# A change to a kernel

A Trainium2 kernel in raw Bass. Each change is traced through the code before it is run; then its result is given, and at the end why.

## The inputs

From the reference program:

~~~python
kernel_name = 'mk_gnn_preln_d2_gnn_r8_91cdb6'
~~~

The reference program's inputs, by name, type and shape:

~~~text
x: float32 [6250, 128]
src: int32 [206250]
dst: int32 [206250]
edge_attr_50: float32 [206250, 50]
edge_type_3: int32 [206250]
node_type_3: int32 [6250]
L0_gnn_emb_table: float32 [3, 128]
L0_gnn_W: float32 [3, 128, 128]
L0_gnn_att_src: float32 [3, 128]
L0_gnn_att_dst: float32 [3, 128]
L0_gnn_bias: float32 [3, 128]
L1_gnn_fW1: float32 [50, 128]
L1_gnn_fb1: float32 [128]
L1_gnn_fW2: float32 [128, 128]
L1_gnn_fb2: float32 [128]
L1_gnn_dW: float32 [128, 128]
L1_gnn_db: float32 [128]
L1_gnn_uW1: float32 [128, 128]
L1_gnn_ub1: float32 [128]
L1_gnn_uW2: float32 [128, 128]
L1_gnn_ub2: float32 [128]
~~~

## The kernel

This version passes the check below. Parts that the changes do not touch are left out, as marked.

~~~python
import numpy as np
import concourse.bass as bass
from concourse import mybir
from contextlib import ExitStack
N, D, NT, RBF = 6250, 128, 3, 50
E = 206250
P = 128
CH = 6
UE = CH * P
SL = 6
NU = -(-E // (UE * SL)) * SL
TURNS = NU // SL
EP = NU * UE
W = 32
KEYS = NT * W
G = 7
TILES = -(-N // P)
GROUPS = TILES // G
GN = G * P
NP = TILES * P
NW = NP + W
PASSES = NP // W
ROW = 132
TQ = NU // 3
SLOPE = 0.2
EPS = 1e-5
BIG = 1e30
# ... lines 28 to 30 left out
ALU, ACT, AX = mybir.AluOpType, mybir.ActivationFunctionType, mybir.AxisListType
def gather(eng, out, table, idx, done):
    eng.indirect_dma_start(out=out, out_offset=None, in_=table[:, :],
                           in_offset=bass.IndirectOffsetOnAxis(ap=idx, axis=0)).then_inc(done, 16)
class Held:
    def __init__(self, nc, ctx):
        sb = lambda name, shape, dt=fp32: ctx.enter_context(nc.sbuf_tensor(name, shape, dt))
# ... lines 38 to 42 left out
        self.slope = c[:, 3 * P:4 * P]
        self.iota = c[:, 4 * P:4 * P + KEYS]
        self.kind = c[:, 4 * P + KEYS:]
        self.rows_w = sb("rows_w", [P, NT, 64])
# ... lines 47 to 55 left out
def constants():
    c = np.zeros((P, 4 * P + KEYS + 1), np.float32)
    c[:, 0:P] = np.eye(P)
    c[:, P:2 * P] = 1
    c[32, 2 * P:3 * P] = -1
    c[:, 3 * P:4 * P] = SLOPE
    c[:, 4 * P:4 * P + KEYS] = np.arange(KEYS)
    c[:, 4 * P + KEYS] = np.arange(P)
    return c
def node_groups(body):
    def run(eng):
        body(0, 0, True)
        with eng.Fori(0, (GROUPS - 1) // 2) as i:
            body(2 * i + 1, 1, False)
            body(2 * i + 2, 0, False)
    return run
def prepare(nc, h, a, acc, state, typ, table):
    with ExitStack() as ctx:
        sb = lambda name, shape, dt=fp32: ctx.enter_context(nc.sbuf_tensor("pr_" + name, shape, dt))
        pb = lambda name, n=1024: ctx.enter_context(nc.psum_tensor("pr_" + name, [P, n], fp32))
        sem = lambda name: ctx.enter_context(nc.semaphore("pr_" + name))
# ... lines 77 to 93 left out
        def _(sp):
            def types(g):
                sp.dma_start(nt_i[:, :], a["node_type_3"][0:1, bass.ds(g * GN, GN)].to_broadcast([3, GN])).then_inc(nt_in, 16)
            sp.dma_start(x[:, 0, :, :], a["x"][0, :, :, :]).then_inc(x_in[0], 16)
            types(0)
# ... lines 99 to 128 left out
            def store(g, s, count, first):
                if not first:
                    pool.wait_ge(out_done[1 - s], 16 * count)
                    pool.sem_inc(rows_free[1 - s], 1)
                pool.wait_ge(s_feat, g + 1)
                pool.wait_ge(s_as, g + 1)
                pool.dma_start(table[bass.ds(g * GN, GN), :].rearrange("(t p) r -> p t r", p=P), rows[:, s, :, :]).then_inc(out_done[s], 16)
# ... lines 136 to 141 left out
        def _(pe):
            def embeddings(g):
                pe.wait_ge(s_onehot, g + 1)
                for t in range(G):
                    last = nc.tensor.matmul(ps_e[:, t * P:(t + 1) * P], nt1h[:, t * P:(t + 1) * P], emb[:, :], start=True, stop=True)
                last.then_inc(s_emb, 1)
            def turn(g, s):
                pe.wait_ge(s_feat, g + 1)
                for t in range(G):
                    last = nc.tensor.transpose(ps_x[:, t * P:(t + 1) * P], rows[:, s, t, 0:D], h.ident)
                last.then_inc(s_turn, 1)
            def scores(g, first):
                pe.wait_ge(s_xt, g + 1)
                if not first:
                    pe.wait_ge(s_as, g)
                for t in range(G):
                    last = nc.tensor.matmul(ps_s[:, 8 + NT * t:8 + NT * t + NT], xt[:, t * P:(t + 1) * P], score[:, 0:NT], start=True, stop=True)
                last.then_inc(s_scores, 1)
# ... lines 160 to 179 left out
            for k in range(2):
                for q in range(3):
                    last = nc.tensor.matmul(ps_l[:, k * 512 + q * TQ:k * 512 + (q + 1) * TQ],
                                            col[0:TQ, k, q:q + 1].to_broadcast([TQ, P]), h.ident[0:TQ, 0:TQ],
                                            start=True, stop=True)
            last.then_inc(s_spread, 1)
# ... lines 186 to 197 left out
        def _(act):
            def finish_group(g, s):
                act.wait_ge(s_xt, g + 1)
                nc.scalar.copy(acc[:, :, bass.ds(g * GN, GN)], xt[:, :].unsqueeze(1).to_broadcast([P, NT, GN])).then_inc(s_acc, 1)
                act.wait_ge(s_scores, g + 1)
                nc.scalar.copy(rows[:, s, :, D:D + NT], ps_s[:, 8:8 + NT * G].rearrange("p (t k) -> p t k", k=NT)).then_inc(s_as, 1)
            def group(g, s, first):
                act.wait_ge(s_var, g + 1)
                nc.scalar.activation(dev[:, :], moments[:, :, 1], ACT.Sqrt, bias=eps[:, :]).then_inc(s_dev, 1)
                act.wait_ge(s_shift, g + 1)
                for t in range(G):
                    last = nc.scalar.activation(relu[:, t, :], x[:, s, t, :], ACT.Relu, bias=shift[:, t:t + 1], scale=inv[:, t:t + 1])
                last.then_inc(s_relu, 1)
                if not first:
                    finish_group(g - 1, 1 - s)
# ... lines 213 to 216 left out
        def _(dve):
            def normalised(g, s, count, first):
                dve.wait_ge(s_relu, g + 1)
                dve.wait_ge(s_emb, g + 1)
                dve.wait_ge(rows_free[s], count + 1)
                nc.vector.tensor_tensor(rows[:, s, :, 0:D], relu[:, :, :], ps_e[:, 0:GN].rearrange("p (t f) -> p t f", t=G), ALU.add).then_inc(s_feat, 1)
            def turned(g, first):
                dve.wait_ge(s_turn, g + 1)
                if not first:
                    dve.wait_ge(s_acc, g)
                    dve.wait_ge(s_scores, g)
                nc.vector.tensor_copy(xt[:, :], ps_x[:, 0:GN]).then_inc(s_xt, 1)
            def group(g, s, count, before, first=False):
# ... lines 230 to 247 left out
                nc.vector.scalar_tensor_tensor(out=shift[:, :], in0=moments[:, :, 0], scalar=-1.0, in1=inv[:, :],
                                               op0=ALU.mult, op1=ALU.mult).then_inc(s_shift, 1)
                if before:
                    turned(g - 1, before[-1])
# ... lines 252 to 265 left out
            nc.vector.tensor_copy(h.rows_w[:, :, 0], score[:, NT:2 * NT])
            nc.vector.tensor_tensor(h.rows_w[:, :, 32], score[:, 0:NT], score[:, NT:2 * NT], ALU.add)
            group(1, 1, 0, (0, 0, True))
            dve.wait_ge(s_turned, 1)
# ... lines 270 to 288 left out
            dve.wait_ge(s_steps, 4)
            nc.vector.tensor_scalar(h.narrow[:, :], h.wide[:, :], -1.0, 1.0, ALU.mult, ALU.add)
            nc.vector.tensor_scalar(h.passes[:, :], h.wide[:, :], PASSES - 1.0, 1.0, ALU.mult, ALU.add)
            turned(g, False)
STEPS = 8
def start_pass(nc, dve, h, r, steps, key_ready, begun, rel, typ=None):
    done = [0]
    def link(ins):
        done[0] += 1
        ins.then_inc(steps, 1)
        dve.wait_ge(steps, r * STEPS + done[0])
    link(nc.vector.tensor_tensor(h.base[:, :], h.ubase[:, :], h.narrow[:, :].to_broadcast([P, NU]), ALU.mult))
    link(nc.vector.tensor_tensor(h.base[:, :], h.base[:, :], h.sweep[:, :].to_broadcast([P, NU]), ALU.add))
    nc.vector.tensor_copy(h.base_i[:, :], h.base[:, :])
    link(nc.vector.tensor_tensor(rel, h.dst[:, :, :], h.base[:, :].unsqueeze(2).to_broadcast([P, NU, CH]), ALU.subtract))
    link(nc.vector.scalar_tensor_tensor(out=h.sweep[:, :], in0=h.wide[:, :], scalar=float(W), in1=h.sweep[:, :], op0=ALU.mult, op1=ALU.add))
    link(nc.vector.tensor_scalar(h.key[:, :, :], rel, -0.5, None, ALU.is_gt))
    link(nc.vector.scalar_tensor_tensor(out=h.key[:, :, :], in0=rel, scalar=W - 0.5, in1=h.key[:, :, :], op0=ALU.is_lt, op1=ALU.mult))
    if typ is not None:
        link(nc.vector.scalar_tensor_tensor(out=rel, in0=typ[:, :, :], scalar=float(W), in1=rel, op0=ALU.mult, op1=ALU.add))
    link(nc.vector.scalar_tensor_tensor(out=rel, in0=rel, scalar=1.0, in1=h.key[:, :, :], op0=ALU.add, op1=ALU.mult))
    if typ is None:
        done[0] += 1
        dve.sem_inc(steps, 1)
    assert done[0] == STEPS
    nc.vector.tensor_scalar(h.key[:, :, :], rel, -1.0, None, ALU.add).then_inc(key_ready, 1)
    dve.wait_ge(key_ready, r + 1)
    dve.sem_inc(begun, 1)
def pass_count(eng, h):
    return eng.value_load(h.passes[0:1, 0:1], min_val=1, max_val=PASSES)
def bases(nc, engine, h, first, count):
    return nc.values_load_multi_w_load_instructions(h.base_i[0:1, bass.ds(first, count)], engines=[engine],
                                                    min_val=0, max_val=N,
                                                    skip_runtime_bounds_check_because="a destination is a node, a padding edge's is N")[1]
def turns(eng, body):
    body(0, True)
    with eng.Fori(1, TURNS) as i:
        body(i, False)
def load_indices(sp, a, h, idx, idx_in, gathered, landed, also=lambda r, i, s: None, early=lambda: None):
# ... lines 328 to 331 left out
    with sp.Fori(0, passes) as r:
        with sp.Fori(0, TURNS - 1) as i:
            for s in range(SL):
                also(r, i, s)
                sp.wait_ge(gathered[s % XS], GI * (PER * (r * TURNS + i) + s // XS + 1))
                sp.dma_start(idx[s][:, :], a["src"][bass.ds((i + 1) * SL + s, 1), :, :].rearrange("o p c -> (o p) c")).then_inc(idx_in[s], 16)
        for s in range(SL):
            also(r, TURNS - 1, s)
            sp.wait_ge(gathered[s % XS], GI * (PER * (r * TURNS + TURNS - 1) + s // XS + 1))
            sp.dma_start(idx[s][:, :], a["src"][s, :, :]).then_inc(idx_in[s], 16)
    for s in range(SL):
        sp.wait_ge(idx_in[s], 16 * (passes * TURNS + 1))
    sp.sem_inc(landed, 1)
def gather_units(pool, h, table, xg, width, idx, idx_in, gathered, xg_free, pool_turn):
    with pool.Fori(0, pass_count(pool, h)) as r:
        with pool.Fori(0, TURNS) as i:
            for s in range(SL):
                pool.wait_ge(idx_in[s], 16 * (r * TURNS + i + 1))
                pool.wait_ge(xg_free, (r * TURNS + i) * SL + s + 1)
                pool.sem_inc(pool_turn, 1)
                for c in range(CH):
                    gather(pool, xg[:, s % XS, c, 0:width], table, idx[s][:, c:c + 1], gathered[s % XS])
XS = 6
PER = SL // XS
GI = 16 * CH
def attention_edges(nc, h, a, acc, state, typ, table, den):
    with ExitStack() as ctx:
        sb = lambda name, shape, dt=fp32: ctx.enter_context(nc.sbuf_tensor("ae_" + name, shape, dt))
        pb = lambda name: ctx.enter_context(nc.psum_tensor("ae_" + name, [P, 512], fp32))
        sem = lambda name: ctx.enter_context(nc.semaphore("ae_" + name))
        idx = [sb(f"idx{s}", [P, CH], i32) for s in range(SL)]
        xg = sb("xg", [P, XS, CH, ROW])
        oh3, pick = sb("oh3", [P, CH, NT], bf16), sb("pick", [P, CH, NT])
        sc, sc2 = sb("sc", [P, 2, CH]), sb("sc2", [P, 2, CH])
# ... lines 366 to 373 left out
        ps_t, ps_z = pb("ps_t"), pb("ps_z")
        ps_c, ps_a, ps_d = ([pb(f"ps_{k}{b}") for b in range(2)] for k in "cad")
        idx_in = [sem(f"idx_in{s}") for s in range(SL)]
        gathered = [sem(f"gathered{s}") for s in range(XS)]
        landed, xg_free, pool_turn, steps, key_ready, begun, rise_zero = (
            sem(k) for k in "landed xg_free pool_turn steps key_ready begun rise_zero".split())
# ... lines 380 to 382 left out
        row_ps, row_out, row_max, merged, den_out = (sem(k) for k in "row_ps row_out row_max merged den_out".split())
        row_banks = ps_a, ps_c, ps_d
        block = ctx.enter_context(nc.Block())
        def kv(ap):
            return ap.rearrange("p (t n) -> p t n", t=NT)
        @block.sync
        def _(sp):
            load_indices(sp, a, h, idx, idx_in, gathered, landed)
            sp.wait_ge(merged, 1)
            for t in range(NT):
                sp.dma_start(den[:, t, :], state[64:65, t, 0:NP].rearrange("o (p c) -> o p c", p=P)).then_inc(den_out, 16)
            sp.wait_ge(den_out, 16 * NT)
        @block.gpsimd
        def _(pool):
            gather_units(pool, h, table, xg, ROW, idx, idx_in, gathered, xg_free, pool_turn)
        @block.scalar
        def _(act):
# ... lines 400 to 407 left out
                def exps(n, s):
                    b = s % 2
                    act.wait_ge(s_sub, n)
                    for c in range(CH):
                        nc.scalar.activation(by_chunk[b][:, c, :], by_chunk[b][:, c, :], ACT.Exp, bias=sc2[:, b, c:c + 1])
                    act.wait_ge(s_fall, n)
                    nc.scalar.activation(rescale[:, b, :], ps_d[b][:, KEYS:2 * KEYS], ACT.Exp).then_inc(s_e, 1)
                def turn(i, first):
                    for s in range(SL):
                        n, b = (r * TURNS + i) * SL + s + 1, s % 2
                        if not (first and s < 1):
                            exps(n - 1, (s - 1) % SL)
                        if not (first and s < 2):
                            act.wait_ge(s_sum, n - 2)
                        act.wait_ge(s_dst, n)
                        act.wait_ge(s_score, n)
                        for c in range(CH):
                            last = nc.scalar.activation(by_chunk[b][:, c, :], ps_c[b][:, 0:KEYS], ACT.Relu, bias=sc[:, b, c:c + 1])
                        last.then_inc(s_pre, 1)
# ... lines 427 to 429 left out
        def _(pe):
            pe.sem_inc(xg_free, XS)
            with pe.Fori(0, GROUPS) as g:
                for t in range(NT):
# ... lines 434 to 441 left out
            with pe.Fori(0, pass_count(pe, h)) as r:
                def sums(n, s, chunks):
                    b = s % 2
                    for c in chunks:
                        last = nc.tensor.matmul(ps_a[b][:, 0:KEYS], xg[:, s % XS, c, 0:D], by_chunk[b][:, c, :], start=(c == 0), stop=(c == CH - 1))
                    if CH - 1 in chunks:
                        last.then_inc(xg_free, 1)
                        for c in range(CH):
                            last = nc.tensor.matmul(ps_d[b][64:65, 0:KEYS], h.ones[:, 0:1], by_chunk[b][:, c, :], start=(c == 0), stop=(c == CH - 1))
                        last.then_inc(s_sum, 1)
                def turn(i, first):
                    base = bases(nc, mybir.EngineType.PE, h, i * SL, SL)
                    for s in range(SL):
# ... lines 455 to 460 left out
                        pe.wait_ge(s_highk, n)
                        nc.tensor.matmul(ps_z[0:65, 0:KEYS], high_k[:, :].to_broadcast([KEYS, 65]), h.ident[0:KEYS, 0:KEYS], start=True, stop=False)
                        nc.tensor.matmul(kv(ps_z[0:65, 0:KEYS]), h.ones[0:1, 0:65], state[0:1, :, bass.ds(base[s], W)], start=False, stop=True).then_inc(s_z, 1)
                        if lag1:
# ... lines 465 to 478 left out
        def _(dve):
            nc.vector.memset(rise[:, :, :], 0.0).then_inc(rise_zero, 1)
            with dve.Fori(0, pass_count(dve, h)) as r:
                def look_up(n, s, i, unit, part):
                    b = s % 2
                    if part == "off":
                        keys = h.key[:, bass.ds(unit, 1), :].rearrange("p o c -> p (o c)")
                        nc.vector.tensor_tensor(off[:, s % 3, :, :], h.iota.unsqueeze(1).to_broadcast([P, CH, KEYS]),
                                                keys.unsqueeze(2).to_broadcast([P, CH, KEYS]), ALU.not_equal).then_inc(s_off, 1)
                    elif part == "type":
                        types = typ[:, bass.ds(unit, 1), :].rearrange("p o c -> p (o c)")
                        nc.vector.tensor_tensor(oh3[:, :, :], types.unsqueeze(2).to_broadcast([P, CH, NT]),
                                                h.iota[:, 0:NT].unsqueeze(1).to_broadcast([P, CH, NT]), ALU.is_equal).then_inc(s_oh, 1)
                    elif part == "pick":
                        dve.wait_ge(gathered[s % XS], GI * (PER * (r * TURNS + i) + s // XS + 1))
                        dve.wait_ge(s_oh, n)
                        nc.vector.tensor_tensor(pick[:, :, :], oh3[:, :, :], xg[:, s % XS, :, D:D + NT], ALU.mult).then_inc(s_pick, 1)
                    elif part == "score":
                        dve.wait_ge(s_pick, n)
                        nc.vector.tensor_reduce(out=sc[:, b, :], in_=pick[:, :, :], op=ALU.add, axis=AX.X).then_inc(s_score, 1)
                    else:
                        dve.wait_ge(s_score, n)
                        nc.vector.tensor_scalar(sc2[:, b, :], sc[:, b, :], SLOPE, None, ALU.mult)
                def mask(n, s):
                    dve.wait_ge(s_off, n)
                    dve.wait_ge(s_score, n)
                    nc.vector.scalar_tensor_tensor(out=masked, in0=off[:, s % 3, :, :], scalar=-BIG,
                                                   in1=sc[:, s % 2, :].unsqueeze(2).to_broadcast([P, CH, KEYS]), op0=ALU.mult, op1=ALU.add).then_inc(s_masked, 1)
                def highest(n):
                    dve.wait_ge(s_masked, n)
                    nc.vector.tensor_reduce(out=high[:, :], in_=masked.rearrange("p c k -> p k c"), op=ALU.max, axis=AX.X).then_inc(s_high, 1)
                def highest_key(n):
                    dve.wait_ge(s_turned, n)
                    nc.vector.tensor_reduce(out=high_k[:, :], in_=ps_t[0:KEYS, 0:P], op=ALU.max, axis=AX.X).then_inc(s_highk, 1)
                def raise_max(n, base, part, fresh):
# ... lines 514 to 519 left out
                    elif part == 1:
                        dve.wait_ge(s_top, n)
                        nc.vector.scalar_tensor_tensor(out=rise[32:33, 0, :], in0=ps_z[32:33, 0:KEYS], scalar=SLOPE, in1=top[32:33, :],
                                                       op0=ALU.mult, op1=ALU.max).then_inc(s_new, 1)
                    elif part == 2:
                        dve.wait_ge(s_new, n)
# ... lines 526 to 529 left out
                def less_max(n, s):
                    b = s % 2
                    dve.wait_ge(s_pre, n)
                    dve.wait_ge(s_c, n)
                    nc.vector.scalar_tensor_tensor(out=by_chunk[b], in0=by_chunk[b], scalar=1.0 - SLOPE,
                                                   in1=ps_c[b][:, KEYS:2 * KEYS].unsqueeze(1).to_broadcast([P, CH, KEYS]),
                                                   op0=ALU.mult, op1=ALU.add).then_inc(s_sub, 1)
                def weights(n, s):
                    b = s % 2
                    dve.wait_ge(s_e, n)
                    nc.vector.scalar_tensor_tensor(out=e[:, b, :], in0=off[:, s % 3, :, :].rearrange("p c k -> p (c k)"), scalar=0.0,
                                                   in1=e[:, b, :], op0=ALU.is_equal, op1=ALU.min).then_inc(s_wgt, 1)
                def scale_sums(n, s, base, fresh):
                    win = bass.ds(base, W)
                    if not fresh:
                        dve.wait_ge(s_acc, n - 1)
                    nc.vector.tensor_tensor(acc[:, :, win], acc[:, :, win], kv(rescale[:, s % 2, :]), ALU.mult).then_inc(s_scaled, 1)
                def scale_denominators(n, s, base, fresh):
                    win = bass.ds(base, W)
                    if not fresh:
                        dve.wait_ge(s_den, n - 1)
                    nc.vector.tensor_tensor(state[64:65, :, win], state[64:65, :, win], kv(rescale[64:65, s % 2, :]), ALU.mult).then_inc(s_dscaled, 1)
                def add_sums(n, s, base):
                    b = s % 2
                    win = bass.ds(base, W)
                    dve.wait_ge(s_scaled, n)
                    dve.wait_ge(s_sum, n)
                    nc.vector.tensor_tensor(acc[:, :, win], acc[:, :, win], kv(ps_a[b][:, 0:KEYS]), ALU.add).then_inc(s_acc, 1)
                    dve.wait_ge(s_dscaled, n)
                    nc.vector.tensor_tensor(state[64:65, :, win], state[64:65, :, win], kv(ps_d[b][64:65, 0:KEYS]), ALU.add).then_inc(s_den, 1)
                def step(n, s, i, unit, base, stages, fresh):
                    look, chain, weigh, merge = (k in stages for k in range(4))
# ... lines 562 to 595 left out
                def turn(i, first):
                    back = 0 if first else 3
                    base = bases(nc, mybir.EngineType.DVE, h, i * SL - back, SL - 1 + back)
                    for s in range(SL):
                        step((r * TURNS + i) * SL + s + 1, s, i, i * SL + s, lambda k: base[s + back - k],
                             [k for k in range(4) if not first or k <= s], first)
                start_pass(nc, dve, h, r, steps, key_ready, begun, rel, typ)
                with dve.If(r < 1), dve.Fori(0, GROUPS) as g:
                    dve.wait_ge(row_out, NT * g + 2 * NT)
                    own = state[32:33, :, bass.ds(g * GN, GN)]
                    nc.vector.scalar_tensor_tensor(out=own, in0=own, scalar=SLOPE, in1=own, op0=ALU.mult, op1=ALU.max).then_inc(row_max, 1)
                turns(dve, turn)
                base = bases(nc, mybir.EngineType.DVE, h, NU - 3, 3)
# ... lines 609 to 613 left out
def finish_attention(nc, h, a, acc, den, rden, table, y):
    with ExitStack() as ctx:
        sb = lambda name, shape, dt=fp32: ctx.enter_context(nc.sbuf_tensor("fa_" + name, shape, dt))
        pb = lambda name: ctx.enter_context(nc.psum_tensor("fa_" + name, [P, 1024], fp32))
        sem = lambda name: ctx.enter_context(nc.semaphore("fa_" + name))
# ... lines 619 to 626 left out
        x_in, d_in = ([sem(f"{k}{s}") for s in range(2)] for k in ("x_in", "d_in"))
        (s_inverted, rden_out, w_in, t_done, t_free, epsilon, s_att, s_out, s_x1, s_stats, s_begun, s_var,
         s_dev, s_inv, s_shift, s_relu, s_y, s_turned, s_ht, s_hd, s_hdc) = (sem(k) for k in (
             "inverted rden_out w_in t_done t_free eps att out x1 stats begun var dev inv shift relu y "
             "turned ht hd hdc").split())
        block = ctx.enter_context(nc.Block())
        @block.sync
        def _(sp):
            def load_den(g, s):
                sp.dma_start(inv_den[:, s, :, :], rden[:, bass.ds(g * GN, GN)].rearrange("(o t) n -> o t n", o=1).to_broadcast([P, NT, GN])).then_inc(d_in[s], 16)
            def load_x(g):
                if g > 1:
                    sp.wait_ge(s_y, g - 1)
                sp.dma_start(x[:, g % 2, :, :], a["x"][g, :, :, :]).then_inc(x_in[g % 2], 16)
            sp.dma_start(w[:, :, :], a["L0_gnn_W"].rearrange("t i o -> i t o")).then_inc(w_in, 16)
            sp.dma_start(bias[:, :], a["L0_gnn_bias"][:, :]).then_inc(w_in, 16)
            load_x(0)
            sp.dma_start(dw[:, :], a["L1_gnn_dW"][:, :]).then_inc(w_in, 16)
            sp.dma_start(db[:, :], a["L1_gnn_db"].rearrange("(o f) -> o f", o=1).to_broadcast([P, D])).then_inc(w_in, 16)
            load_x(1)
            sp.wait_ge(s_inverted, 1)
            sp.dma_start(rden.rearrange("t (p c) -> p t c", p=P), r[:, :, :]).then_inc(rden_out, 16)
            sp.wait_ge(rden_out, 16)
            for g in range(2):
                load_den(g, g)
            for g in range(2, GROUPS):
                sp.wait_ge(s_att, g - 1)
                load_den(g, g % 2)
                if g > 2:
                    load_x(g - 1)
            load_x(GROUPS - 1)
        @block.gpsimd
        def _(pool):
            pool.sem_inc(t_free, 1)
            with pool.Fori(0, GROUPS) as g:
                pool.wait_ge(s_hdc, g + 1)
                pool.dma_start(table[bass.ds(g * GN, GN), :].rearrange("(t p) r -> p t r", p=P), hd[:, :, :]).then_inc(t_done, 16)
                pool.wait_ge(t_done, 16 * g + 16)
                pool.sem_inc(t_free, 1)
        @block.tensor
        def _(pe):
            def project(g, s):
                pe.wait_ge(s_att, g + 1)
                for j in range(G):
                    for t in range(NT):
                        nc.tensor.matmul(ps_o[:, j * P:(j + 1) * P], att[:, s, t, j * P:(j + 1) * P], w[:, t, :], start=(t == 0), stop=False)
                    last = nc.tensor.matmul(ps_o[:, j * P:(j + 1) * P], h.ones[0:NT, :], bias[:, :], start=False, stop=True)
                last.then_inc(s_out, 1)
            def turn(g):
                pe.wait_ge(s_relu, g + 1)
                for j in range(G):
                    last = nc.tensor.transpose(ps_h[:, j * P:(j + 1) * P], relu[:, j, :], h.ident)
                last.then_inc(s_turned, 1)
            def messages(g, first):
                pe.wait_ge(s_ht, g + 1)
                if not first:
                    pe.wait_ge(s_hdc, g)
                for j in range(G):
                    last = nc.tensor.matmul(ps_m[:, j * P:(j + 1) * P], ht[:, j * P:(j + 1) * P], dw[:, :], start=True, stop=True)
                last.then_inc(s_hd, 1)
            def group(g, s, first):
                pe.wait_ge(s_x1, g + 1)
                project(g + 1, 1 - s)
                turn(g)
                messages(g, first)
            pe.wait_ge(w_in, 64)
            project(0, 0)
            group(0, 0, True)
            with pe.Fori(0, (GROUPS - 3) // 2) as i:
                group(2 * i + 1, 1, False)
                group(2 * i + 2, 0, False)
            group(GROUPS - 2, 1, False)
            turn(GROUPS - 1)
            messages(GROUPS - 1, False)
        @block.scalar
        def _(act):
            def group(g, s, first):
                act.wait_ge(s_var, g + 1)
                nc.scalar.activation(dev[:, :], moments[:, :, 1], ACT.Sqrt, bias=eps[:, :]).then_inc(s_dev, 1)
                act.wait_ge(s_shift, g + 1)
                if not first:
                    act.wait_ge(s_y, g)
                for j in range(G):
                    last = nc.scalar.activation(relu[:, j, :], x[:, s, j, :], ACT.Relu, bias=shift[:, j:j + 1], scale=inv[:, j:j + 1])
                last.then_inc(s_relu, 1)
                act.wait_ge(s_turned, g + 1)
                if not first:
                    act.wait_ge(s_hd, g)
                nc.scalar.copy(ht[:, :], ps_h[:, 0:GN]).then_inc(s_ht, 1)
            act.wait_ge(epsilon, 1)
            node_groups(group)(act)
        @block.vector
        def _(dve):
            def normalise_sums(g, s, count):
                dve.wait_ge(d_in[s], 16 * count + 16)
                nc.vector.tensor_tensor(att[:, s, :, :], acc[:, :, bass.ds(g * GN, GN)], inv_den[:, s, :, :], ALU.mult).then_inc(s_att, 1)
            def store_messages(g):
                dve.wait_ge(s_hd, g + 1)
                dve.wait_ge(t_free, g + 1)
                nc.vector.tensor_tensor(hd[:, :, :], ps_m[:, 0:GN].rearrange("p (t f) -> p t f", t=G),
                                        db[:, :].unsqueeze(1).to_broadcast([P, G, D]), ALU.add).then_inc(s_hdc, 1)
            def group(g, s, count, first, ahead):
                dve.wait_ge(x_in[s], 16 * count + 16)
                dve.wait_ge(s_out, g + 1)
                xf = x[:, s, :, :].rearrange("p t f -> p (t f)")
                nc.vector.tensor_tensor(xf, xf, ps_o[:, 0:GN], ALU.add).then_inc(s_x1, 1)
                dve.wait_ge(s_x1, g + 1)
                for j in range(G):
                    last = nc.vector.bn_stats(stats[:, j, :], x[:, s, j, :])
                last.then_inc(s_stats, 1)
                dve.wait_ge(s_stats, g + 1)
                dve.sem_inc(s_begun, 1)
                for j in range(G):
                    last = nc.vector.bn_aggr(moments[:, j, :], stats[:, j, :])
                last.then_inc(s_var, 1)
                if not first:
                    store_messages(g - 1)
                dve.wait_ge(s_dev, g + 1)
                nc.vector.reciprocal(inv[:, :], dev[:, :]).then_inc(s_inv, 1)
                dve.wait_ge(s_inv, g + 1)
                nc.vector.scalar_tensor_tensor(out=shift[:, :], in0=moments[:, :, 0], scalar=-1.0, in1=inv[:, :],
                                               op0=ALU.mult, op1=ALU.mult).then_inc(s_shift, 1)
                if ahead:
                    normalise_sums(g + 2, s, count + 1)
                dve.wait_ge(s_relu, g + 1)
                nc.vector.tensor_tensor(y[:, bass.ds(g, 1), :, :].rearrange("p o t f -> p (o t) f"), x[:, s, :, :], relu[:, :, :], ALU.add).then_inc(s_y, 1)
            nc.vector.memset(eps[:, :], EPS).then_inc(epsilon, 1)
            nc.vector.reciprocal(r[:, :, :], den[:, :, :]).then_inc(s_inverted, 1)
            dve.wait_ge(w_in, 64)
            normalise_sums(0, 0, 0)
            normalise_sums(1, 1, 0)
            group(0, 0, 0, True, True)
            with dve.Fori(0, (GROUPS - 3) // 2) as i:
                group(2 * i + 1, 1, i, False, True)
                group(2 * i + 2, 0, i + 1, False, True)
            group(GROUPS - 2, 1, (GROUPS - 2) // 2, False, False)
            group(GROUPS - 1, 0, (GROUPS - 1) // 2, False, False)
            store_messages(GROUPS - 1)
def convolution_edges(nc, h, a, acc, update, table):
    with ExitStack() as ctx:
        sb = lambda name, shape, dt=fp32: ctx.enter_context(nc.sbuf_tensor("ce_" + name, shape, dt))
        pb = lambda name, n=1024: ctx.enter_context(nc.psum_tensor("ce_" + name, [P, n], fp32))
        sem = lambda name: ctx.enter_context(nc.semaphore("ce_" + name))
        H = UE // 2
        fw1, fb1, fw2, fb2 = sb("fw1", [RBF, D]), sb("fb1", [D, 1]), sb("fw2", [D, D]), sb("fb2", [P, D])
        idx = [sb(f"idx{s}", [P, CH], i32) for s in range(SL)]
        xg = sb("xg", [P, XS, CH, D])
        ea = sb("ea", [RBF, XS, UE])
        hid = sb("hid", [P, 2, UE])
        msg = sb("msg", [P, 3, CH, D])
        hot = sb("hot", [P, 3, CH, W])
        rel = sb("rel", [P, NU, CH])
        ps_h = pb("ps_h")
        ps_f = [pb(f"ps_f{b}") for b in range(2)]
        ps_a = [pb(f"ps_a{b}", 512) for b in range(2)]
        idx_in = [sem(f"idx_in{s}") for s in range(SL)]
        sem_landed = sem("landed")
        gathered = [sem(f"gathered{s}") for s in range(XS)]
        ea_in = [sem(f"ea_in{s}") for s in range(XS)]
        (w_in, xg_free, pool_turn, ea_free, steps, key_ready, begun, cleared, s_hid, s_act, s_flt, s_bias, s_hot, s_msg, s_sum, s_acc) = (
            sem("c_" + k) for k in "w_in xg_free pool_turn ea_free steps key_ready begun cleared hid act flt bias hot msg sum acc".split())
        block = ctx.enter_context(nc.Block())
        @block.sync
        def _(sp):
            def weights():
                sp.dma_start(fw1[:, :], a["L1_gnn_fW1"][:, :]).then_inc(w_in, 16)
                sp.dma_start(fb1[:, :], a["L1_gnn_fb1"].rearrange("(f o) -> f o", o=1)).then_inc(w_in, 16)
                sp.dma_start(fw2[:, :], a["L1_gnn_fW2"][:, :]).then_inc(w_in, 16)
                sp.dma_start(fb2[:, :], a["L1_gnn_fb2"].rearrange("(o f) -> o f", o=1).to_broadcast([P, D])).then_inc(w_in, 16)
                update.load(sp, a)
            def attributes(r, i, s):
                n = (r * TURNS + i) * SL + s + 1
                sp.wait_ge(s_hid, n)
                sp.dma_start(ea[:, s % XS, :], a["edge_attr_50"][:, bass.ds((i * SL + s) * UE, UE)]).then_inc(ea_in[s % XS], 16)
            load_indices(sp, a, h, idx, idx_in, gathered, sem_landed, attributes, weights)
        @block.scalar
        def _(act):
            act.wait_ge(w_in, 64)
            with act.Fori(0, pass_count(act, h)) as r:
                def turn(i, first):
                    for s in range(SL):
                        n, b = (r * TURNS + i) * SL + s + 1, s % 2
                        act.wait_ge(s_hid, n + XS)
                        if not (first and s < 2):
                            act.wait_ge(s_flt, n - 2)
                        nc.scalar.activation(hid[:, b, :].rearrange("p (k e) -> p k e", k=2), ps_h[:, :].rearrange("p (k e) -> p k e", k=2)[:, :, 0:H],
                                             ACT.Silu, bias=fb1[:, :]).then_inc(s_act, 1)
                turns(act, turn)
        @block.gpsimd
        def _(pool):
            gather_units(pool, h, table, xg, D, idx, idx_in, gathered, s_msg, pool_turn)
        @block.tensor
        def _(pe):
            pe.sem_inc(s_hid, XS)
            pe.wait_ge(w_in, 64)
            with pe.Fori(0, pass_count(pe, h)) as r:
                def filters(n, s, fresh):
                    b = s % 2
                    pe.wait_ge(s_act, n)
                    if not fresh:
                        pe.wait_ge(s_bias, n - 2)
                    for c in range(CH):
                        last = nc.tensor.matmul(ps_f[b][:, c * D:(c + 1) * D], hid[:, b, c * P:(c + 1) * P], fw2[:, :], start=True, stop=True)
                    last.then_inc(s_flt, 1)
                def sums(n, s, fresh):
                    if not fresh:
                        pe.wait_ge(s_acc, n - 2)
                    pe.wait_ge(s_msg, n + XS)
                    for c in range(CH):
                        last = nc.tensor.matmul(ps_a[s % 2][:, 0:W], msg[:, s % 3, c, :], hot[:, s % 3, c, :], start=(c == 0), stop=(c == CH - 1))
                    last.then_inc(s_sum, 1)
                def turn(i, first):
                    for s in range(SL):
                        n = (r * TURNS + i) * SL + s + 1
                        if not (first and s < 1):
                            pe.wait_ge(s_act, n - 1)
                        pe.wait_ge(ea_in[s % XS], 16 * (PER * (r * TURNS + i) + s // XS + 1))
                        for k in range(2):
                            last = nc.tensor.matmul(ps_h[:, k * 512:k * 512 + H], fw1[:, :], ea[:, s % XS, k * H:(k + 1) * H], start=True, stop=True)
                        last.then_inc(s_hid, 1)
                        if not (first and s < 1):
                            filters(n - 1, (s - 1) % SL, first and s < 3)
                        if not (first and s < 3):
                            sums(n - 3, (s - 3) % SL, first and s < 5)
                turns(pe, turn)
                n = (r + 1) * NU
                filters(n, SL - 1, False)
                for s in range(3):
                    sums(n - 2 + s, SL - 3 + s, False)
        @block.vector
        def _(dve):
            dve.sem_inc(s_msg, XS)
            nc.vector.memset(h.sweep[:, :], 0.0).then_inc(cleared, 1)
            nc.vector.memset(acc[:, :], 0.0).then_inc(cleared, 1)
            dve.wait_ge(cleared, 2)
            dve.wait_ge(w_in, 64)
            with dve.Fori(0, pass_count(dve, h)) as r:
                def one_hot(unit, s):
                    keys = h.key[:, bass.ds(unit, 1), :].rearrange("p o c -> p (o c)")
                    nc.vector.tensor_tensor(hot[:, s % 3, :, :], h.iota[:, 0:W].unsqueeze(1).to_broadcast([P, CH, W]),
                                            keys.unsqueeze(2).to_broadcast([P, CH, W]), ALU.is_equal).then_inc(s_hot, 1)
                def messages(n, s, count):
                    dve.wait_ge(s_flt, n)
                    nc.vector.tensor_tensor(msg[:, s % 3, :, :], ps_f[s % 2][:, 0:CH * D].rearrange("p (c f) -> p c f", c=CH),
                                            fb2[:, :].unsqueeze(1).to_broadcast([P, CH, D]), ALU.add).then_inc(s_bias, 1)
                    dve.wait_ge(s_bias, n)
                    dve.wait_ge(gathered[s % XS], GI * count)
                    nc.vector.tensor_tensor(msg[:, s % 3, :, :], msg[:, s % 3, :, :], xg[:, s % XS, :, :], ALU.mult).then_inc(s_msg, 1)
                def merge(n, s, base, fresh):
                    dve.wait_ge(s_sum, n)
                    if not fresh:
                        dve.wait_ge(s_acc, n - 1)
                    win = bass.ds(base, W)
                    nc.vector.tensor_tensor(acc[:, win], acc[:, win], ps_a[s % 2][:, 0:W], ALU.add).then_inc(s_acc, 1)
                def turn(i, first):
                    back = 0 if first else 4
                    base = bases(nc, mybir.EngineType.DVE, h, i * SL - back, SL - 4 + back)
                    for s in range(SL):
                        t = r * TURNS + i
                        n, v = t * SL + s + 1, (s - 1) % SL
                        if not (first and s < 4):
                            merge(n - 4, (s - 4) % SL, base[s + back - 4], first and s == 4)
                        if not (first and s < 1):
                            one_hot(i * SL + s - 1, v)
                            messages(n - 1, v, PER * t + v // XS + 1 - (PER if s == 0 else 0))
                start_pass(nc, dve, h, r, steps, key_ready, begun, rel[:, :, :])
                turns(dve, turn)
                n = (r + 1) * NU
                base = bases(nc, mybir.EngineType.DVE, h, NU - 4, 4)
                merge(n - 3, SL - 4, base[0], False)
                one_hot(NU - 1, SL - 1)
                messages(n, SL - 1, PER * TURNS * (r + 1))
                for s in range(1, 4):
                    merge(n - 3 + s, SL - 4 + s, base[s], False)
                dve.wait_ge(s_acc, n)
class Update:
    def __init__(self, nc, ctx):
        sb = lambda name, shape: ctx.enter_context(nc.sbuf_tensor("up_" + name, shape, fp32))
        self.w1, self.b1, self.w2, self.b2 = sb("w1", [D, D]), sb("b1", [D, 1]), sb("w2", [D, D]), sb("b2", [P, D])
        self.loaded = ctx.enter_context(nc.semaphore("up_loaded"))
    def load(self, sp, a):
        sp.dma_start(self.w1[:, :], a["L1_gnn_uW1"][:, :]).then_inc(self.loaded, 16)
        sp.dma_start(self.b1[:, :], a["L1_gnn_ub1"].rearrange("(f o) -> f o", o=1)).then_inc(self.loaded, 16)
        sp.dma_start(self.w2[:, :], a["L1_gnn_uW2"][:, :]).then_inc(self.loaded, 16)
        sp.dma_start(self.b2[:, :], a["L1_gnn_ub2"].rearrange("(o f) -> o f", o=1).to_broadcast([P, D])).then_inc(self.loaded, 16)
def finish(nc, h, acc, update, y, out):
    with ExitStack() as ctx:
        sb = lambda name, shape, dt=fp32: ctx.enter_context(nc.sbuf_tensor("fi_" + name, shape, dt))
        pb = lambda name: ctx.enter_context(nc.psum_tensor("fi_" + name, [P, 1024], fp32))
        sem = lambda name: ctx.enter_context(nc.semaphore("fi_" + name))
        hid = sb("hid", [P, 2, GN])
        ps_u, ps_y = [pb(f"ps_u{s}") for s in range(2)], [pb(f"ps_y{s}") for s in range(2)]
        (out_done, s_u, s_hid, s_v, s_bias, s_y) = (sem(k) for k in "out_done u hid v bias y".split())
        half = GN // 2
        block = ctx.enter_context(nc.Block())
        @block.sync
        def _(sp):
            with sp.Fori(0, GROUPS) as g:
                sp.wait_ge(s_y, g + 1)
                sp.dma_start(out[bass.ds(g * GN, GN), :].rearrange("(t p) f -> p t f", p=P),
                             y[:, bass.ds(g, 1), :, :].rearrange("p o t f -> p (o t) f")).then_inc(out_done, 16)
            sp.wait_ge(out_done, 16 * GROUPS)
        @block.tensor
        def _(pe):
            def first_product(g, s):
                for k in range(2):
                    last = nc.tensor.matmul(ps_u[s][:, k * 512:k * 512 + half], update.w1[:, :],
                                            acc[:, bass.ds(g * GN + k * half, half)], start=True, stop=True)
                last.then_inc(s_u, 1)
            def second_product(g, s, fresh):
                pe.wait_ge(s_hid, g + 1)
                if not fresh:
                    pe.wait_ge(s_y, g - 1)
                for j in range(G):
                    last = nc.tensor.matmul(ps_y[s][:, j * P:(j + 1) * P], hid[:, s, j * P:(j + 1) * P], update.w2[:, :], start=True, stop=True)
                last.then_inc(s_v, 1)
            pe.wait_ge(update.loaded, 64)
            first_product(0, 0)
            for g in range(2):
                first_product(g + 1, 1 - g)
                second_product(g, g, True)
            with pe.Fori(0, (GROUPS - 3) // 2) as i:
                for s in range(2):
                    first_product(2 * i + s + 3, 1 - s)
                    second_product(2 * i + s + 2, s, False)
            second_product(GROUPS - 1, 0, False)
        @block.scalar
        def _(act):
            act.wait_ge(update.loaded, 64)
            def hidden(g, s, fresh):
                act.wait_ge(s_u, g + 1)
                if not fresh:
                    act.wait_ge(s_v, g - 1)
                nc.scalar.activation(hid[:, s, :].rearrange("p (k n) -> p k n", k=2), ps_u[s][:, :].rearrange("p (k n) -> p k n", k=2)[:, :, 0:half],
                                     ACT.Silu, bias=update.b1[:, :]).then_inc(s_hid, 1)
            hidden(0, 0, True)
            hidden(1, 1, True)
            with act.Fori(0, (GROUPS - 3) // 2) as i:
                hidden(2 * i + 2, 0, False)
                hidden(2 * i + 3, 1, False)
            hidden(GROUPS - 1, 0, False)
        @block.vector
        def _(dve):
            dve.wait_ge(update.loaded, 64)
            def add_bias(g):
                of = y[:, bass.ds(g, 1), :, :].rearrange("p o t f -> p (o t) f")
                nc.vector.tensor_tensor(of, of, update.b2[:, :].unsqueeze(1).to_broadcast([P, G, D]), ALU.add).then_inc(s_bias, 1)
            def add_update(g, s):
                dve.wait_ge(s_v, g + 1)
                dve.wait_ge(s_bias, g + 1)
                of = y[:, bass.ds(g, 1), :, :].rearrange("p o t f -> p (o t f)")
                nc.vector.tensor_tensor(of, of, ps_y[s][:, 0:GN], ALU.add).then_inc(s_y, 1)
            add_bias(0)
            with dve.Fori(0, (GROUPS - 1) // 2) as i:
                for s in range(2):
                    add_bias(2 * i + s + 1)
                    add_update(2 * i + s, s)
            add_update(GROUPS - 1, 0)
def program(nc, a, out):
    table0 = nc.dram_tensor("table0", (NP, ROW), fp32).ap()
    table1 = nc.dram_tensor("table1", (NP, D), fp32).ap()
    rden = nc.dram_tensor("rden", (NT, NP), fp32).ap()
    with ExitStack() as ctx:
        h = Held(nc, ctx)
        sums = ctx.enter_context(nc.sbuf_tensor("sums", [P, NT, NW], fp32))
        den = ctx.enter_context(nc.sbuf_tensor("den", [P, NT, NP // P], fp32))
        with nc.sbuf_tensor("state", [P, NT, NW], fp32) as state, nc.sbuf_tensor("typ", [P, NU, CH], bf16) as typ:
            prepare(nc, h, a, sums, state, typ, table0)
            attention_edges(nc, h, a, sums, state, typ, table0, den)
        y = ctx.enter_context(nc.sbuf_tensor("y", [P, GROUPS, G, D], fp32))
        finish_attention(nc, h, a, sums, den, rden, table1, y)
        update = Update(nc, ctx)
        messages = sums[:, 0, :]
        convolution_edges(nc, h, a, messages, update, table1)
        finish(nc, h, messages, update, y, out)
def kernel(**inputs):
    import concourse.bacc as bacc
    from concourse.bass_utils import run_bass_kernel_spmd
    def padded(v, n, fill):
        return np.concatenate([v, np.full((n - v.shape[0],) + v.shape[1:], fill, v.dtype)])
    def by_unit(v, fill):
        return padded(np.asarray(v), EP, fill).reshape(NU, CH, P).transpose(0, 2, 1)
    given = {k: np.asarray(v) for k, v in inputs.items()}
    arrays = {k: given[k] for k in (
        "L0_gnn_emb_table", "L0_gnn_W", "L0_gnn_bias", "L1_gnn_fW1", "L1_gnn_fb1", "L1_gnn_fW2", "L1_gnn_fb2",
        "L1_gnn_dW", "L1_gnn_db", "L1_gnn_uW1", "L1_gnn_ub1", "L1_gnn_uW2", "L1_gnn_ub2")}
    arrays["cst"] = constants()
    arrays["x"] = padded(given["x"], NP, 0).reshape(GROUPS, G, P, D).transpose(0, 2, 1, 3)
    arrays["node_type_3"] = padded(given["node_type_3"], NP, 0).reshape(1, NP)
    arrays["src"] = by_unit(given["src"], 0)
    arrays["dst"] = by_unit(given["dst"], N).transpose(1, 0, 2)
    arrays["edge_type_3"] = by_unit(given["edge_type_3"], 0).transpose(1, 0, 2)
    arrays["edge_attr_50"] = padded(given["edge_attr_50"], EP, 0).T
    arrays["w_t"] = given["L0_gnn_W"].transpose(2, 0, 1)
    arrays["att"] = np.concatenate([given["L0_gnn_att_src"], given["L0_gnn_att_dst"]]).T
    nc = bacc.Bacc("TRN2", target_bir_lowering=False, num_devices=1)
    arrays = {"in_" + k: np.ascontiguousarray(v) for k, v in arrays.items()}
    a = {k[3:]: nc.dram_tensor(k, v.shape, mybir.dt.from_np(v.dtype), kind="ExternalInput").ap() for k, v in arrays.items()}
    out = nc.dram_tensor("out_x", (NP, D), fp32, kind="ExternalOutput").ap()
    program(nc, a, out)
    r = run_bass_kernel_spmd(nc, [arrays], core_ids=[0])
    return r.results[0]["out_x"][:N]
~~~

## The check

Each version is built for the chip and then run in the instruction-level simulator with its race detector on. The run must end, and the outputs must be finite and agree with the reference within bounds. A version can fail by a data race, a semaphore race, a deadlock, NaN or inf, wrong values, a read of memory that it has not written, or a refusal by the build. The simulator fills memory that was never written with NaN and refuses most reads of bytes that still belong to an earlier tile.

## Change 1, to the kernel above

~~~diff
--- before.py
+++ after.py
@@ -779,6 +779,7 @@
         ps_h = pb("ps_h")
         ps_f = [pb(f"ps_f{b}") for b in range(2)]
         ps_a = [pb(f"ps_a{b}", 512) for b in range(2)]
+        key_of = ps_a[0][:, 256:256 + W]
         idx_in = [sem(f"idx_in{s}") for s in range(SL)]
         sem_landed = sem("landed")
         gathered = [sem(f"gathered{s}") for s in range(XS)]
@@ -824,7 +825,7 @@
                     b = s % 2
                     pe.wait_ge(s_act, n)
                     if not fresh:
-                        pe.wait_ge(s_bias, n - 2)
+                        pe.wait_ge(s_msg, n - 2 + XS)
                     for c in range(CH):
                         last = nc.tensor.matmul(ps_f[b][:, c * D:(c + 1) * D], hid[:, b, c * P:(c + 1) * P], fw2[:, :], start=True, stop=True)
                     last.then_inc(s_flt, 1)
@@ -858,20 +859,21 @@
             dve.sem_inc(s_msg, XS)
             nc.vector.memset(h.sweep[:, :], 0.0).then_inc(cleared, 1)
             nc.vector.memset(acc[:, :], 0.0).then_inc(cleared, 1)
-            dve.wait_ge(cleared, 2)
+            nc.vector.tensor_copy(key_of, h.iota[:, 0:W]).then_inc(cleared, 1)
+            dve.wait_ge(cleared, 3)
             dve.wait_ge(w_in, 64)
             with dve.Fori(0, pass_count(dve, h)) as r:
                 def one_hot(unit, s):
                     keys = h.key[:, bass.ds(unit, 1), :].rearrange("p o c -> p (o c)")
-                    nc.vector.tensor_tensor(hot[:, s % 3, :, :], h.iota[:, 0:W].unsqueeze(1).to_broadcast([P, CH, W]),
+                    nc.vector.tensor_tensor(hot[:, s % 3, :, :], key_of.unsqueeze(1).to_broadcast([P, CH, W]),
                                             keys.unsqueeze(2).to_broadcast([P, CH, W]), ALU.is_equal).then_inc(s_hot, 1)
                 def messages(n, s, count):
+                    filt = ps_f[s % 2][:, 0:CH * D].rearrange("p (c f) -> p c f", c=CH)
                     dve.wait_ge(s_flt, n)
-                    nc.vector.tensor_tensor(msg[:, s % 3, :, :], ps_f[s % 2][:, 0:CH * D].rearrange("p (c f) -> p c f", c=CH),
-                                            fb2[:, :].unsqueeze(1).to_broadcast([P, CH, D]), ALU.add).then_inc(s_bias, 1)
+                    nc.vector.tensor_tensor(filt, filt, fb2[:, :].unsqueeze(1).to_broadcast([P, CH, D]), ALU.add).then_inc(s_bias, 1)
                     dve.wait_ge(s_bias, n)
                     dve.wait_ge(gathered[s % XS], GI * count)
-                    nc.vector.tensor_tensor(msg[:, s % 3, :, :], msg[:, s % 3, :, :], xg[:, s % XS, :, :], ALU.mult).then_inc(s_msg, 1)
+                    nc.vector.tensor_tensor(msg[:, s % 3, :, :], filt, xg[:, s % XS, :, :], ALU.mult).then_inc(s_msg, 1)
                 def merge(n, s, base, fresh):
                     dve.wait_ge(s_sum, n)
                     if not fresh:
~~~

### Trace

1. The diff in order, all inside `convolution_edges`.
 (a) `key_of = ps_a[0][:, 256:256 + W]` is a new view of columns 256..287 of PSUM tensor `ps_a0`.
 (b) `filters` replaces the wait `s_bias >= n - 2` by `s_msg >= n - 2 + XS`.
 (c) A DVE `tensor_copy` of `h.iota[:, 0:W]` into `key_of` is added, and the `cleared` wait goes from 2 to 3.
 (d) `one_hot` reads `key_of` where it read `h.iota`.
 (e) `messages` adds the bias in place in `ps_f[s % 2]`, then multiplies from there into `msg`.

2. Space and legality. No new tensor is allocated. `ps_a0` is 512 fp32, which is 2 KiB, one bank. `PSUM` use stays at 2 + 2·2 + 2·1 = 8 banks. Columns 256..287 do not overlap `ps_a[b][:, 0:W]`, columns 0..31. The new DVE writes to PSUM are fp32, and each new DVE instruction has at most one PSUM tensor input: `key_of` with `keys`, `filt` with `fb2`, `filt` with `xg`. All are legal operands.

3. Is `key_of` written before its first read? The copy increments `cleared`, and DVE waits for 3 before its loop. The increments total three, once per launch. Its source is columns 0..31 of the iota, values 0..31, the same values that `one_hot` used before. The initialisation is sound.

4. Do the matmuls destroy `key_of`? `sums` runs `matmul(ps_a[s % 2][:, 0:W], ..., start=(c == 0), ...)`. The Trainium skill's PSUM page says that the first-matmul flag clears the written bits over the whole bank but leaves the data of bytes it does not write. No later matmul addresses columns 256..287. The values 0..31 survive by data; this is not the failure.

5. The moved wait in (b). DVE starts `s_msg` with `sem_inc(s_msg, XS)`, 6, and `messages(k)` makes it 6 + k. `filters(3)` therefore waits for 7, meaning that `messages(1)` has finished its multiply out of `ps_f[0]`. `filters(1)` and `filters(2)` are fresh and do not wait. A middle unit, `filters(10)`, waits for 14, the multiply of unit 8, in the same buffer. In the last turn `filters(n, SL - 1, False)` waits for unit n - 2. Since the multiply now reads `ps_f`, this is the proper release.
 Across passes the fresh filters skip the wait, but the tail `sums` of the previous pass waited for `s_msg` at its final unit, so PE already stands behind those reads.

6. Could (b) deadlock? `messages(n - 2)` needs `s_flt` n - 2, issued by PE two units earlier, and its gathers. DVE reaches it after `merge(n - 5)`, which needs `sums(n - 5)`, also issued before `filters(n)`. `sums(n - 3)` precedes `filters(n)` and itself waits for `messages(n - 3)`. No cycle forms.

7. The in-place bias. `dve.wait_ge(s_bias, n)` stands between the add and the multiply, so the read of `filt` follows the write. `msg[:, s % 3]` is written at unit n after `merge(n - 3)` has waited for `s_sum` n - 3, so PE has finished reading that slot. PE's next write to the same `ps_f` pair waits as in step 5. Each `ps_f` is two whole banks, so the other filter's matmuls use other banks. This part holds.

8. Now the bank of `key_of`. Question: can PE write `ps_a[0]` while DVE's `one_hot` reads columns 256..287? The PSUM page says that TensorE writes and VectorE reads of one bank and quadrant collide even at disjoint columns, and that the hardware neither stalls nor arbitrates. Both accesses cover all 128 partitions, so all four quadrants are shared. An ordering is required.

9. What orders them. At DVE unit n the order is `merge(n - 4)`, `one_hot` for unit n - 1, `messages(n - 1)`. `merge(n - 4)` waits `s_sum >= n - 4`, so only sums up to n - 4 are known to be finished. On PE, `sums(m)` waits `s_acc >= m - 2` and `s_msg >= m + XS`, so it is behind `messages(m)` and no later DVE instruction by those waits.

10. By hand at the start. Unit 1 has s = 0 and uses `ps_a[0]`. `sums(1)` sits at PE's s = 3, after `filters(3)`, and needs `s_msg >= 7`, satisfied by `messages(1)`. DVE after `messages(1)` issues `one_hot` for unit 2, `messages(2)`, then `one_hot` for unit 3 at s = 3. DVE waits for `s_sum` 1 only in `merge(1)` at s = 4. PE's path to `sums(1)` passes `filters(3)`, which waits for `s_act` 3 and `s_msg` 7; neither follows `one_hot` for unit 2 or 3. Both reads of `key_of` are unordered with six matmuls into the same bank.

11. A middle trip, n = 12. `one_hot` for unit 11 runs after `merge(8)`. `sums(9)` and `sums(10)` may still run: they wait for `messages(9)` and `messages(10)`, both before this `one_hot`. Unit 9 has s = 2 and uses `ps_a[0]`, so the conflict recurs. One of units n - 3 and n - 2 is always odd, hence in `ps_a[0]`.

12. Could the `s_hot` or `s_bias` counts close it? `s_hot` is incremented but no printed line of this stage waits for it. `s_bias` is waited for only by DVE after the change. `s_acc` reaches PE with m - 2, an older merge. No line closes it. Before the change `one_hot` read only SBUF, and `merge` of one bank ran while PE filled the other, with `s_acc` m - 2 guarding reuse.

13. At the tail, `one_hot(NU - 1, SL - 1)` follows `merge(n - 3)` while `sums(n - 2)` and `sums(n - 1)` may run; n - 1 is odd since NU is a multiple of 6, so the same bank is hit again.

14. Weighing. The arithmetic, the in-place filter, the moved wait and the preserved columns hold. The fault is the constant placed in the accumulator bank `ps_a[0]`, read by DVE with no order against PE's `sums`, from unit 2 or 3 of the first pass onward. The bytes are disjoint, so wrong values need not appear, and the only doubt is whether the checker judges by bank; the check names a PSUM bank conflict as a race. The forecast is a failure by such a conflict.

Verdict before the run: it fails with a data race (chance of passing: 7 in 100).

### Result

The version failed with a data race.

~~~text
PsumBankConflict: PSUM bank conflict (core 0): PE WRITE(ce_ps_a0) and the earlier DVE READ(ce_ps_a0) both use PSUM bank 6, partitions 0-31, and nothing orders them: the earlier instruction is DVE instruction #5191 and engine PE is only synchronized with DVE instructions through #5187.
Prior Instruction I-4241 : DVE TensorTensor out=[dt.float32@ce_hot_set+384:[[576, 128], [1, 192]]] in=[dt.float32@ce_ps_a0_set+256:[[512, 128], [0, 6], [1, 32]], dt.bfloat16@key_set+12:[[1620, 128], [1, 6], [0, 32]]] op=AluOpType.is_equal  update:S[ce_c_hot]++1
Current Instruction I-3889 :  PE Matmult wait:S[ce_c_msg]>=R[PE_tmp_3879] out=[dt.float32@ce_ps_a0_set:[[512, 128], [1, 32]]] in=[dt.float32@ce_hot_set:[[576, 128], [1, 32]], dt.float32@ce_msg_set:[[2304, 128], [1, 128]]] start_tensor_calc=True stop_tensor_calc=False tile_size=(128, 128) tile_position=(0, 0) 
~~~

## Trying a fix

Step 10 found this: key_set+12 and hot_set+384 identify DVE #5191 as unit 3's one_hot; the PE Matmult is sums(1)'s first. PE knows DVE only through #5187, fitting messages(1)'s multiply. Bank 6 needs an owner covering every key_of read; ps_f[b] between s_flt and s_msg supplies one.

~~~diff
--- before.py
+++ after.py
@@ -780,5 +780,5 @@
         ps_f = [pb(f"ps_f{b}") for b in range(2)]
         ps_a = [pb(f"ps_a{b}", 512) for b in range(2)]
-        key_of = ps_a[0][:, 256:256 + W]
+        key_of = [ps_f[b][:, CH * D:CH * D + W] for b in range(2)]
         idx_in = [sem(f"idx_in{s}") for s in range(SL)]
         sem_landed = sem("landed")
@@ -820,4 +820,5 @@
         def _(pe):
             pe.sem_inc(s_hid, XS)
+            pe.wait_ge(cleared, 4)
             pe.wait_ge(w_in, 64)
             with pe.Fori(0, pass_count(pe, h)) as r:
@@ -860,11 +861,13 @@
             nc.vector.memset(h.sweep[:, :], 0.0).then_inc(cleared, 1)
             nc.vector.memset(acc[:, :], 0.0).then_inc(cleared, 1)
-            nc.vector.tensor_copy(key_of, h.iota[:, 0:W]).then_inc(cleared, 1)
-            dve.wait_ge(cleared, 3)
+            for b in range(2):
+                nc.vector.tensor_copy(key_of[b], h.iota[:, 0:W]).then_inc(cleared, 1)
+            dve.wait_ge(cleared, 4)
             dve.wait_ge(w_in, 64)
             with dve.Fori(0, pass_count(dve, h)) as r:
-                def one_hot(unit, s):
+                def one_hot(n, unit, s):
+                    dve.wait_ge(s_flt, n)
                     keys = h.key[:, bass.ds(unit, 1), :].rearrange("p o c -> p (o c)")
-                    nc.vector.tensor_tensor(hot[:, s % 3, :, :], key_of.unsqueeze(1).to_broadcast([P, CH, W]),
+                    nc.vector.tensor_tensor(hot[:, s % 3, :, :], key_of[s % 2].unsqueeze(1).to_broadcast([P, CH, W]),
                                             keys.unsqueeze(2).to_broadcast([P, CH, W]), ALU.is_equal).then_inc(s_hot, 1)
                 def messages(n, s, count):
@@ -890,5 +893,5 @@
                             merge(n - 4, (s - 4) % SL, base[s + back - 4], first and s == 4)
                         if not (first and s < 1):
-                            one_hot(i * SL + s - 1, v)
+                            one_hot(n - 1, i * SL + s - 1, v)
                             messages(n - 1, v, PER * t + v // XS + 1 - (PER if s == 0 else 0))
                 start_pass(nc, dve, h, r, steps, key_ready, begun, rel[:, :, :])
@@ -897,5 +900,5 @@
                 base = bases(nc, mybir.EngineType.DVE, h, NU - 4, 4)
                 merge(n - 3, SL - 4, base[0], False)
-                one_hot(NU - 1, SL - 1)
+                one_hot(n, NU - 1, SL - 1)
                 messages(n, SL - 1, PER * TURNS * (r + 1))
                 for s in range(1, 4):
~~~

Each one_hot now reads its own filter buffer after s_flt n and before the multiply whose s_msg count releases that buffer, so filters(n + 2) cannot overlap it. The cleared wait orders both initial copies before the first filters. Columns 768..799 stay unwritten by matmuls and fit the existing 1024. The added s_flt wait only moves an existing wait earlier, past one_hot alone, whose s_hot nothing waits for, so no new cycle appears. The remaining risk is a different fault hidden by the first. Chance of passing: 91 in 100.

The patched version passed the check.

The run confirms that each `one_hot` is now ordered with the `filters` that share its bank; the patched version was not run on a chip. The patch cures the fault and keeps the keys in PSUM and the in-place bias. It gives up letting a `one_hot` run before its unit's `filters` finish, and PE's start now waits for DVE's four initial writes. No run tested the `cleared` wait alone.

## Why change 1 failed

The Trainium skill's PSUM page gives the rule: a TensorE write and a VectorE read of one bank and quadrant at once collide even at disjoint columns, wrong data included. Before the change `one_hot` read only SBUF, through `h.iota` and `h.key`, so its reads needed no order against `sums`; only its write of `hot`, which `sums` reads, did. On the chip the read could return wrong data whenever the two overlap in time.

The trace in hindsight. The forecast of the trace was right, and by the real cause; steps 8 to 10 decided it. Step 9 is false in one clause: where `sums(m)` is not fresh, its wait for `s_acc` m - 2 puts it behind `merge(m - 2)`, which DVE issues after `messages(m)`. The `one_hot` reads of units m + 1 and m + 2 still come later, and `sums(1)` is fresh, so the conclusion stands. Step 14 is also wrong that the check names a PSUM bank conflict: the printed check lists a data race and names no bank conflict. Recounted: 2 + 2·2 + 2·1 = 8 banks, `filters(3)` waits for 7, `filters(10)` for 14, unit 9 has s = 2. The result settles step 14's doubt whether the checker judges by bank. The patched version keeps the in-place filter and the `s_msg` wait of steps 5 and 7, and so supports those closings; that same wait now also guards the reads of `key_of`. The lines that decide the fault are all printed.

To carry over. When a constant or scratch moves into spare columns of a PSUM accumulator bank, check each VectorE or ScalarE access of it against every TensorE write to the same bank and 32-partition quadrant, whatever the columns, and name the wait that orders the pair.
